# A change to a kernel

A Trainium2 kernel in Tile for eight cores. Each change is traced through the code before it is run; then its result is given, and at the end why.

## The inputs

From the reference program:

~~~python
kernel_name = 'mk_sandwich_d1_jaxref_r4_2ba063'
~~~

The reference program's inputs, by name, type and shape, before any split over the cores:

~~~text
L0_attn_x: bfloat16 [16, 512, 256]
L0_attn_wq: bfloat16 [256, 256]
L0_attn_w_down: bfloat16 [256, 128]
L0_attn_wk_up: bfloat16 [128, 256]
L0_attn_wv_up: bfloat16 [128, 256]
L0_attn_wo: bfloat16 [256, 256]
L0_ffn_w1_w: bfloat16 [1024, 256]
L0_ffn_w1_s: bfloat16 [1024]
L0_ffn_w2_w: bfloat16 [1024, 256]
L0_ffn_w2_s: bfloat16 [1024]
L0_ffn_h1_w: bfloat16 [1024, 1024]
L0_ffn_h1_s: bfloat16 [1024]
L0_ffn_h2_w: bfloat16 [1024, 1024]
L0_ffn_h2_s: bfloat16 [1024]
L0_ffn_w3_w: bfloat16 [256, 1024]
L0_ffn_w3_s: bfloat16 [256]
~~~

## The kernel

This version passes the check below.

~~~python
import numpy as np
import ml_dtypes
from concourse import mybir
import concourse.bass as bass
from concourse.masks import make_identity
AF = mybir.ActivationFunctionType
ALU = mybir.AluOpType
BF = mybir.dt.bfloat16
F32 = mybir.dt.float32
EPS = 1e-5
SYNC = mybir.DependencyInfo(mybir.DependencyClass.Sync, mybir.DependencyReason.DATA)
NOSYNC = mybir.DependencyInfo(mybir.DependencyClass.NoSync, mybir.DependencyReason.DATA)
def input_shard_spec():
    return {"L0_attn_x": (("core_a", "core_b", "hbm"), None, None)}
def rope_tables():
    inv = 1.0 / 10000.0 ** (np.arange(0, 16, 2, dtype=np.float32) / 16)
    ang = np.outer(np.arange(512, dtype=np.float32), inv)
    f = np.arange(128)
    cos = np.cos(ang)[:, (f % 16) // 2].T
    sin = np.sin(ang)[:, (f % 16) // 2].T * np.where(f % 2 == 0, -1.0, 1.0)[:, None]
    return np.stack([cos, sin], axis=1).astype(np.float32).astype(ml_dtypes.bfloat16)
def kernel(tc, ins, outs):
    nc = tc.nc
    out = outs[0]
    from contextlib import ExitStack
    with ExitStack() as st:
        cst = st.enter_context(tc.tile_pool(name="cst", bufs=1))
        wk = st.enter_context(tc.tile_pool(name="wk", bufs=2))
        psS = st.enter_context(tc.tile_pool(name="psS", bufs=1, space=bass.MemoryType.PSUM))
        psO = st.enter_context(tc.tile_pool(name="psO", bufs=1, space=bass.MemoryType.PSUM))
        psM = st.enter_context(tc.tile_pool(name="psM", bufs=3, space=bass.MemoryType.PSUM))
        def mm(name="mm"):
            return psM.tile([128, 512], F32, name=name, tag="mm")
        ident = cst.tile([128, 128], BF, name="ident")
        make_identity(nc, ident[:])
        mhalf = cst.tile([128, 4], F32, name="mhalf")
        nc.vector.memset(mhalf[:], -0.5)
        epst = cst.tile([128, 1], F32, name="epst")
        nc.vector.memset(epst[:], EPS)
        onesp = cst.tile([128, 8, 32], BF, name="onesp")
        nc.vector.memset(onesp[:], 0.0)
        for r in range(8):
            nc.vector.memset(onesp[:, r, r:32:8], 1.0)
        mL = cst.tile([128, 128], BF, name="mL")
        nc.vector.memset(mL[:, 0:64], 0.0)
        nc.vector.memset(mL[:, 64:128], 1.0)
        wz = cst.tile([128, 512], BF, name="wz")
        nc.gpsimd.memset(wz[:], 0.0)
        mR = cst.tile([128, 64], BF, name="mR")
        nc.vector.memset(mR[:], -1e30)
        vp = [cst.tile([128, 4, 16, 32], BF, name=f"vp{b}") for b in range(2)]
        for b in range(2):
            nc.vector.memset(vp[b][:], 0.0)
        nc.scalar.preload_act_table(AF.Sqrt)
        x = [[cst.tile([128, 2, 256], BF, name=f"x{b}{q}") for q in range(2)] for b in range(2)]
        xin = ins["L0_attn_x"]
        for b in range(2):
            for q in range(2):
                nc.sync.dma_start(out=x[b][q][:], in_=xin[b, 256 * q:256 * q + 256, :].rearrange("(t p) f -> p t f", p=128))
        wd = cst.tile([128, 2, 128], BF, name="wd")
        nc.scalar.dma_start(out=wd[:], in_=ins["L0_attn_w_down"][:, :].rearrange("(c p) o -> p c o", p=128))
        wq = cst.tile([128, 2, 256], BF, name="wq")
        nc.scalar.dma_start(out=wq[:], in_=ins["L0_attn_wq"][:, :].rearrange("(c p) o -> p c o", p=128))
        wku = cst.tile([128, 256], BF, name="wku")
        nc.scalar.dma_start(out=wku[:], in_=ins["L0_attn_wk_up"][:, :])
        rt = cst.tile([128, 2, 512], BF, name="rt")
        rtab = nc.inline_tensor(rope_tables(), name="rope_tab")
        nc.scalar.dma_start(out=rt[:], in_=rtab[:, :, :])
        wvu = cst.tile([128, 256], BF, name="wvu")
        nc.sync.dma_start(out=wvu[:], in_=ins["L0_attn_wv_up"][:, :])
        sel = cst.tile([128, 4, 128], BF, name="sel")
        r_, c_ = np.arange(128)[:, None], np.arange(128)[None, :]
        stab = np.stack([(r_ == 32 * (c_ // 32) + 4 * ((c_ // 16) % 2) + blk) for blk in range(4)], axis=1)
        stab = nc.inline_tensor(stab.astype(np.float32).astype(ml_dtypes.bfloat16), name="sel_tab")
        nc.sync.dma_start(out=sel[:], in_=stab[:, :, :])
        par = cst.tile([128, 2], F32, name="par")
        ptab = nc.inline_tensor(
            np.stack([((np.arange(128) // 16) % 2 == e).astype(np.float32) for e in (0, 1)], axis=1), name="par_tab")
        nc.sync.dma_start(out=par[:], in_=ptab[:, :])
        wo = cst.tile([128, 2, 256], BF, name="wo")
        nc.sync.dma_start(out=wo[:], in_=ins["L0_attn_wo"][:, :].rearrange("(c p) o -> p c o", p=128))
        def bcast(name, n):
            t = cst.tile([128, n], BF, name=name + "_b")
            nc.sync.dma_start(out=t[:], in_=ins[name][:].unsqueeze(0).broadcast_to([128, n]))
            return t
        srow = cst.tile([32, 128], BF, name="srow")
        scol = cst.tile([128, 32], F32, name="scol")
        hs1 = cst.tile([128, 8], F32, name="hs1")
        cs12 = cst.tile([128, 8], F32, name="cs12")
        def scales():
            pt = psM.tile([128, 32], BF, name="pt", tag="mm")
            nc.tensor.transpose(pt[:], srow[:], ident[0:32, 0:32])
            nc.vector.tensor_copy(scol[:], pt[:])
            nc.vector.tensor_scalar(hs1[:], scol[:, 0:8], 0.5, None, op0=ALU.mult)
            nc.vector.tensor_tensor(cs12[:], hs1[:], scol[:, 8:16], op=ALU.mult)
        def loadT(name, ci, o):
            t = cst.tile([128, ci, o], BF, name=name + "T")
            nc.sync.dma_start_transpose(t[:], ins[name][:, :])
            return t
        w1r = loadT("L0_ffn_w1_w", 2, 1024)
        w2r = loadT("L0_ffn_w2_w", 2, 1024)
        for i, nm in enumerate(("w1", "w2", "h1", "h2")):
            nc.sync.dma_start(out=srow[8 * i:8 * i + 8, :], in_=ins[f"L0_ffn_{nm}_s"][:].rearrange("(m p) -> m p", p=128))
        h1T = loadT("L0_ffn_h1_w", 8, 1024)
        s3b = bcast("L0_ffn_w3_s", 256)
        h2T = loadT("L0_ffn_h2_w", 8, 1024)
        w3r = loadT("L0_ffn_w3_w", 8, 256)
        h1s, h2s = scol[:, 16:24], scol[:, 24:32]
        w1T, w2T, w3T = w1r, w2r, w3r
        def fold3(c):
            nc.gpsimd.tensor_tensor(w3T[:, c, :], w3r[:, c, :], s3b[:], op=ALU.mult)
        class Op:
            __slots__ = ("eng", "cost", "fn", "deps", "acq", "rel", "prio", "fin", "seq", "at")
        ops = []
        def op(eng, cost, fn, deps=(), acq=(), rel=(), prio=0, at=0):
            o = Op()
            o.eng, o.cost, o.fn, o.deps, o.acq, o.rel, o.prio, o.fin, o.seq, o.at = eng, cost, fn, list(deps), list(acq), list(rel), prio, None, len(ops), at
            ops.append(o)
            return o
        ACT_BIAS = 400
        POOLS = {"f1": 1, "mm": 3, "S": 1, "po": 1, "P": 3}
        class Clock:
            TICK, BASE = 3413.3, 8500
            def __init__(self):
                self.count, self.streak = {}, {}
            def rate(self, k):
                if k not in self.streak:
                    self.streak[k] = self.streak.get(k - 1, 0) + 1 if self.count.get(k - 1, 0) >= 3060 else 0
                return {0: 0.8333, 1: 0.4167}.get(self.streak[k], 0.5128)
            def run(self, t, ns, commit):
                cols = ns / 0.5137
                a = t + self.BASE
                counts = {}
                while cols > 0:
                    k = int(a // self.TICK)
                    for z in range(max(self.streak, default=k - 1) + 1, k):
                        self.rate(z)
                    r = self.rate(k)
                    room = (k + 1) * self.TICK - a
                    n = min(cols, room / r)
                    if commit:
                        self.count[k] = self.count.get(k, 0) + n
                    cols -= n
                    a += n * r + 1e-3
                return a - self.BASE
        def schedule():
            clock = Clock()
            free = {"PE": 0, "ACT": 0, "DVE": 0, "POOL": 0}
            relt = {p: [] for p in POOLS}
            held = {}
            pending = list(ops)
            done = set()
            while pending:
                cands = {}
                for o in pending:
                    if any(d.fin is None for d in o.deps):
                        continue
                    best = None
                    for e, c in (o.eng if isinstance(o.eng, tuple) else ((o.eng, o.cost),)):
                        t = max(free[e], o.at)
                        for d in o.deps:
                            t = max(t, d.fin + (60 if d.eng == e else 170))
                        z = t + c + (ACT_BIAS if e == "ACT" else 0)
                        if best is None or z < best[0]:
                            best = (z, t, e, c)
                    _, t, eng, cost = best
                    ok = True
                    need = {}
                    for p in o.acq:
                        k = len(relt[p]) + need.get(p, 0)
                        need[p] = need.get(p, 0) + 1
                        if k >= POOLS[p]:
                            r = relt[p][k - POOLS[p]] if k - POOLS[p] < len(relt[p]) else None
                            if r is None:
                                ok = False
                                break
                            t = max(t, r + 170)
                    if ok:
                        cands.setdefault(eng, []).append((t, o, eng, cost))
                assert cands, [(o.eng, o.seq) for o in pending][:5]
                best = None
                for e, l in cands.items():
                    t0 = min(c[0] for c in l)
                    pick = min(((c[1].prio, c[1].seq) + c for c in l if c[0] <= t0 + 80), key=lambda z: z[:3])
                    if best is None or pick[2] < best[0]:
                        best = pick[2:]
                t, o, eng, cost = best
                multi = isinstance(o.eng, tuple)
                o.eng = eng
                o.fin = clock.run(t, cost, True) if eng == "PE" else t + cost
                free[o.eng] = o.fin
                held[o] = []
                for p in o.acq:
                    held[o].append((p, len(relt[p])))
                    relt[p].append(None)
                for r in o.rel:
                    for p, k in held[r]:
                        relt[p][k] = o.fin
                pending.remove(o)
                o.fn(eng) if multi else o.fn()
        def copy_on(e, dst, src):
            nc.scalar.copy(dst, src) if e == "ACT" else nc.vector.tensor_copy(dst, src)
        def cop(act, dve, fn, deps=(), acq=(), rel=(), prio=0):
            return op((("ACT", act), ("DVE", dve)), 0, fn, deps, acq, rel, prio)
        W512 = 263
        def stats_ops(key, srcs, deps, prio, psum=False, pre=None):
            n = len(srcs)
            d = {}
            def f():
                if pre:
                    pre()
                stt = wk.tile([128, n, 6], F32, name="stt", tag=f"stt{n}", bufs=4)
                d["mv"] = wk.tile([128, n, 2], F32, name="mv", tag=f"mv{n}", bufs=4)
                d["rs"] = wk.tile([128, n], F32, name="rs", tag=f"rs{n}", bufs=4)
                for i, s_ in enumerate(srcs):
                    nc.vector.bn_stats(stt[:, i, :], s_())
                for i in range(n):
                    nc.vector.bn_aggr(d["mv"][:, i, :], stt[:, i, :])
                nc.vector.tensor_scalar(d["rs"][:], d["mv"][:, :, 1], EPS, None, op0=ALU.add)
            def g():
                nc.gpsimd.tensor_tensor(d["rs"][:], d["rs"][:], mhalf[:, 0:n], op=ALU.pow)
            o1 = op("DVE", 470 * n + 130, f, deps, prio=prio)
            o2 = op("POOL", 700, g, [o1], prio=prio)
            return d, o2
        def apply_ln(d, i, dst, src):
            nc.vector.tensor_scalar(dst, src, d["mv"][:, i, 0:1], d["rs"][:, i:i + 1], op0=ALU.subtract, op1=ALU.mult)
        wqs = cst.tile([128, 2, 256], BF, name="wqs")
        wkus = cst.tile([128, 256], BF, name="wkus")
        def swapped():
            v = lambda t, i: t.rearrange("p (n two) -> p n two", two=2)[:, :, i]
            for i in range(2):
                for c in range(2):
                    nc.gpsimd.tensor_copy(v(wqs[:, c, :], i), v(wq[:, c, :], 1 - i))
                nc.gpsimd.tensor_copy(v(wkus[:], i), v(wku[:], 1 - i))
        SUBS = [(0, 0), (1, 0), (0, 1), (1, 1)]
        xnT = {s_: cst.tile([128, 2, 256], BF, name=f"xnT{s_[0]}{s_[1]}") for s_ in SUBS}
        qT = {s_: cst.tile([128, 2, 256], BF, name=f"qT{s_[0]}{s_[1]}") for s_ in SUBS}
        kT = {s_: cst.tile([128, 2, 2, 256], BF, name=f"kT{s_[0]}{s_[1]}") for s_ in SUBS}
        latT = {s_: cst.tile([128, 256], BF, name=f"latT{s_[0]}{s_[1]}") for s_ in SUBS}
        x2 = cst.tile([128, 8, 256], F32, name="x2")
        shift = cst.tile([128, 8], F32, name="shift")
        x2T = {s_: cst.tile([128, 2, 256], BF, name=f"x2T{s_[0]}{s_[1]}") for s_ in SUBS}
        def proj(s_, prio, first=False, hold=()):
            b, q = s_
            xs = x[b][q]
            xn = []
            at = {(0, 0): 2700, (1, 0): 3500, (0, 1): 4000, (1, 1): 4500}[s_]
            if first:
                d = {}
                def st():
                    stt = wk.tile([128, 2, 6], F32, name="stt", tag="stt2", bufs=4)
                    d["mv"] = wk.tile([128, 2, 2], F32, name="mv", tag="mv2", bufs=4)
                    d["rs"] = wk.tile([128, 2], F32, name="rs", tag="rs2", bufs=4)
                    for t in range(2):
                        nc.vector.bn_stats(stt[:, t, :], xs[:, t, :])
                    for t in range(2):
                        nc.vector.bn_aggr(d["mv"][:, t, :], stt[:, t, :])
                def sq():
                    nc.scalar.activation(d["rs"][:], d["mv"][:, :, 1], AF.Sqrt, bias=epst[:])
                    nc.scalar.preload_act_table(AF.Exp)
                a0 = op("DVE", 850, st, prio=prio, at=at)
                a1 = op("ACT", 200, sq, [a0], prio=prio)
                pre = lambda: nc.vector.reciprocal(d["rs"][:], d["rs"][:])
            else:
                d, a1 = stats_ops(None, [lambda t=t: xs[:, t, :] for t in range(2)], [op("POOL", 0, lambda: None, hold, prio=prio, at=at)], prio)
                pre = lambda: None
            def ap(eng, t):
                if t == 0:
                    pre()
                xt = wk.tile([128, 256], BF, name="xn", bufs=8)
                (nc.vector if eng == "DVE" else nc.gpsimd).tensor_scalar(xt[:], xs[:, t, :], d["mv"][:, t, 0:1], d["rs"][:, t:t + 1], op0=ALU.subtract, op1=ALU.mult)
                xn.append(xt)
            alt = (("DVE", 330),) if first else (("DVE", 270), ("POOL", 1220))
            a2 = op(alt, 0, lambda eng: ap(eng, 0), [a1], prio=prio)
            a2 = op(alt, 0, lambda eng: ap(eng, 1), [a2], prio=prio)
            T = {}
            def tr():
                T["pt"] = psM.tile([128, 2, 256], BF, name="pt", tag="mm")
                for t in range(2):
                    for c in range(2):
                        nc.tensor.transpose(T["pt"][:, c, 128 * t:128 * t + 128], xn[t][:, 128 * c:128 * c + 128], ident[:])
            a3 = op("PE", 280, tr, [a2], acq=["mm"], prio=prio)
            a4 = cop(480, 340, lambda e: copy_on(e, xnT[s_][:], T["pt"][:]), [a3], rel=[a3], prio=prio)
            xT = xnT[s_]
            def lat():
                T["lat"] = mm()
                for c in range(2):
                    nc.tensor.matmul(T["lat"][:, 0:256], lhsT=wd[:, c, :], rhs=xT[:, c, :], start=(c == 0), stop=(c == 1))
            a5 = op("PE", 270, lat, [a4], acq=["mm"], prio=prio)
            a6 = cop(290, 340, lambda e: copy_on(e, latT[s_][:], T["lat"][:, 0:256]), [a5], rel=[a5], prio=prio)
            def qk(dst_name, Ws, rhs):
                T[dst_name] = []
                for W in Ws:
                    ps = mm()
                    T[dst_name].append(ps)
                    n = len(rhs())
                    for g in range(2):
                        for c, r_ in enumerate(rhs()):
                            lw = W[:, c, 128 * g:128 * g + 128] if n == 2 else W[:, 128 * g:128 * g + 128]
                            nc.tensor.matmul(ps[:, 256 * g:256 * g + 256], lhsT=lw, rhs=r_, start=(c == 0), stop=(c == n - 1))
            def rope_ops(name, dst, g0, n, deps, rel):
                tok = slice(256 * q, 256 * q + 256)
                cosb, sinb = [rt[:, i, tok].unsqueeze(1).broadcast_to([128, n, 256]) for i in range(2)]
                v = lambda t: t[:].rearrange("p (a b) -> p a b", a=2)[:, g0:g0 + n]
                R = {}
                def r1():
                    R["a"] = wk.tile([128, 2, 256], BF, name="ra", bufs=3)
                    nc.vector.tensor_tensor(R["a"][:, 0:n], v(T[name][0]), cosb, op=ALU.mult)
                def r2():
                    R["s"] = wk.tile([128, 2, 256], BF, name="sh", bufs=3)
                    nc.vector.tensor_tensor(R["s"][:, 0:n], v(T[name][1]), sinb, op=ALU.mult)
                def r3(eng):
                    (nc.vector if eng == "DVE" else nc.gpsimd).tensor_tensor(dst()[:, g0:g0 + n], R["a"][:, 0:n], R["s"][:, 0:n], op=ALU.add)
                o1 = op("DVE", 310 * n, r1, deps, prio=prio)
                o2 = op("DVE", 310 * n, r2, deps + [o1], rel=rel, prio=prio)
                return op((("DVE", 340 if n == 2 else 210),) + (() if first else (("POOL", 1110),)), 0, r3, [o2], prio=prio)
            def kr():
                if "kr" not in T:
                    T["kr"] = wk.tile([128, 2, 256], BF, name="kr")
                return T["kr"]
            def km(eng, e, g0, n):
                (nc.vector if eng == "DVE" else nc.gpsimd).tensor_scalar(kT[s_][:, e, g0:g0 + n, :], T["kr"][:, g0:g0 + n], par[:, e:e + 1], None, op0=ALU.mult)
            q1 = op("PE", 1060, lambda: qk("q", (wq, wqs), lambda: [xT[:, c, :] for c in range(2)]), [a4], acq=["mm", "mm"], prio=prio)
            kacq = ["mm"] if first else ["mm", "mm"]
            if first:
                def kk(i):
                    ps = psO.tile([128, 512], F32, name="po") if i else mm()
                    T.setdefault("k", []).append(ps)
                    for g in range(2):
                        nc.tensor.matmul(ps[:, 256 * g:256 * g + 256], lhsT=(wku, wkus)[i][:, 128 * g:128 * g + 128], rhs=latT[s_][:], start=True, stop=True)
                k0 = op("PE", 500, lambda: kk(0), [a6], acq=["mm"], prio=prio)
                k1 = op("PE", 500, lambda: kk(1), [k0], acq=["po"], prio=prio)
                rq0 = rope_ops("q", lambda: qT[s_], 0, 1, [q1], [])
                rk0 = rope_ops("k", kr, 0, 1, [k1], [])
                m0 = [op("DVE", 160, lambda e=e: km("DVE", e, 0, 1), [rk0], prio=prio) for e in range(2)]
                rq1 = rope_ops("q", lambda: qT[s_], 1, 1, [q1, m0[1]], [q1])
                rk1 = rope_ops("k", kr, 1, 1, [k1, m0[1]], [k0, k1])
                m1 = [op("DVE", 160, lambda e=e: km("DVE", e, 1, 1), [rk1], prio=prio) for e in range(2)]
                qd, kd = [rq0, rq1], [m0, m1]
            else:
                k1 = op("PE", 540, lambda: qk("k", (wku, wkus), lambda: [latT[s_][:]]), [a6], acq=["mm", "mm"], prio=prio)
                k2 = rope_ops("k", kr, 0, 2, [k1], [k1])
                k3 = [op((("DVE", 270), ("POOL", 1540)), 0, lambda eng, e=e: km(eng, e, 0, 2), [k2], prio=prio) for e in range(2)]
                q2 = rope_ops("q", lambda: qT[s_], 0, 2, [q1], [q1])
                qd, kd = [q2, q2], [k3, k3]
            def v():
                T["v"] = mm()
                for t2 in range(2):
                    nc.tensor.matmul(T["v"][:, 256 * t2:256 * t2 + 256], lhsT=latT[s_][:, 128 * t2:128 * t2 + 128], rhs=wvu[:], start=True, stop=True)
            def ve(eng):
                src = T["v"][:].rearrange("p (n e d) -> p n e d", e=2, d=16)
                for e in range(2):
                    dst = vp[b][:, 2 * q:2 * q + 2, :, 16 * e:16 * e + 16].rearrange("p t (n e) d -> p (t n) e d", e=2)[:, :, e, :]
                    copy_on(eng, dst, src[:, :, e, :])
            v1 = op("PE", 270, v, [a6], acq=["mm"], prio=prio)
            v2 = cop(720, 670, ve, [v1], rel=[v1], prio=prio + 0.1)
            return {"q": qd, "k": kd, "v": v2}
        last_exp = [None]
        def attn(s_, pr, prio):
            b, qb = s_
            T = {}
            outs_ = []
            for g in range(2):
                first_av, prev = None, None
                for e in range(2):
                    for kp in range(qb + 1):
                        diag = kp == qb
                        w = 384 if diag else 512
                        key = (g, e, kp)
                        def S(g=g, e=e, kp=kp, diag=diag, key=key):
                            Sp = psS.tile([128, 4, 512], F32, name="S")
                            T["S", key] = Sp
                            for i in range(2):
                                c0 = 128 if (diag and i == 1) else 0
                                for j in range(4):
                                    r = slice(32 * j, 32 * j + 32)
                                    nc.tensor.matmul(Sp[:, j, 256 * i:256 * i + 256 - c0],
                                                     lhsT=kT[b, kp][r, e, g, 128 * i:128 * i + 128],
                                                     rhs=qT[b, qb][r, g, c0:256], start=(i == 0 or not diag), stop=not diag, skip_group_check=True)
                                if diag:
                                    for j in range(4):
                                        r = slice(32 * j, 32 * j + 32)
                                        nc.tensor.matmul(Sp[:, j, 256 * i:256 * i + 64], lhsT=mL[r, :], rhs=mR[r, :], start=False, stop=(i == 1), skip_group_check=True)
                        def E(key=key, w=w):
                            P = wk.tile([128, 4, 512], BF, name="P", bufs=3)
                            T["P", key] = P
                            nc.scalar.activation(P[:, :, 0:w], T["S", key][:, :, 0:w], AF.Exp, scale=0.25)
                        def A(g=g, e=e, kp=kp, diag=diag, key=key):
                            P = T["P", key]
                            if e == 0 and kp == 0:
                                T["po", g] = psO.tile([128, 512], F32, name="po")
                            po = T["po", g]
                            for i in range(2):
                                kt = 2 * kp + i
                                c0 = 128 if (diag and i == 1) else 0
                                for j in range(4):
                                    nc.tensor.matmul(po[32 * j:32 * j + 32, c0:256], lhsT=vp[b][:, kt, 8 * g + 2 * j + e, :], rhs=P[:, j, 256 * i:256 * i + 256 - c0],
                                                     start=(e == 0 and kp == 0 and i == 0), stop=(e == 1 and diag and i == 1), skip_group_check=True)
                                for blk in range(c0 // 64, 4):
                                    o0 = 256 * i + 64 * blk - c0
                                    for j in range(4):
                                        nc.tensor.matmul(po[32 * j:32 * j + 32, 256:320], lhsT=onesp[:, 4 * e + blk, :], rhs=P[:, j, o0:o0 + 64],
                                                         start=False, stop=(e == 1 and diag and i == 1 and blk == 3), skip_group_check=True)
                        deps = [pr[b, kp]["k"][g][e], pr[s_]["q"][g]] + ([last_exp[0]] if last_exp[0] else [])
                        s1 = op("PE", 260 if diag else 300, S, [d for d in deps], acq=["S"], prio=prio)
                        e1 = op("ACT", 1340 if diag else 1770, E, [s1], acq=["P"], rel=[s1], prio=prio)
                        a1 = op("PE", 420 if diag else 600, A, [e1, pr[b, kp]["v"]] + ([prev] if prev else []), acq=(["po"] if first_av is None else []), rel=[e1], prio=prio + 0.05)
                        if first_av is None:
                            first_av = a1
                        prev = a1
                        outs_.append(e1)
                def rec(g=g):
                    T["rec", g] = wk.tile([128, 64], BF, name="rec")
                    with nc.allow_low_precision("softmax denominators"):
                        nc.vector.reciprocal(T["rec", g][:], T["po", g][:, 256:320])
                def sl(g=g):
                    T["bc", g] = mm("bc")
                    for blk in range(4):
                        nc.tensor.matmul(T["bc", g][:, 64 * blk:64 * blk + 64], lhsT=sel[:, blk, :], rhs=T["rec", g][:], start=True, stop=True)
                def cp(eng, g=g):
                    T["bcs", g] = wk.tile([128, 256], BF, name="bcs")
                    copy_on(eng, T["bcs", g][:], T["bc", g][:, 0:256])
                def nm(g=g):
                    if "oT" not in T:
                        T["oT"] = wk.tile([128, 2, 256], BF, name="oT")
                    nc.vector.tensor_tensor(T["oT"][:, g, :], T["po", g][:, 0:256], T["bcs", g][:], op=ALU.mult)
                r1 = op("DVE", 470, rec, [prev], prio=prio)
                r2 = op("PE", 170, sl, [r1], acq=["mm"], prio=prio)
                r3 = cop(290, 340, cp, [r2], rel=[r2], prio=prio)
                T["n", g] = op("DVE", 350, nm, [r3], rel=[first_av], prio=prio)
            T0 = 4 * b + 2 * qb
            o_prio = prio + 0.02
            def wo_():
                T["y"] = mm()
                for t in range(2):
                    for g in range(2):
                        nc.tensor.matmul(T["y"][:, 256 * t:256 * t + 256], lhsT=T["oT"][:, g, 128 * t:128 * t + 128], rhs=wo[:, g, :], start=(g == 0), stop=(g == 1))
            w1 = op("PE", 540, wo_, [T["n", 0], T["n", 1]], acq=["mm"], prio=o_prio)
            d1, p1 = stats_ops(None, [lambda t=t: T["y"][:, 256 * t:256 * t + 256] for t in range(2)], [w1], o_prio)
            def res(t):
                nc.vector.scalar_tensor_tensor(x2[:, T0 + t, :], T["y"][:, 256 * t:256 * t + 256], d1["rs"][:, t:t + 1], x[b][qb][:, t, :], op0=ALU.mult, op1=ALU.add)
                if t == 1:
                    nc.vector.tensor_tensor(shift[:, T0:T0 + 2], d1["mv"][:, :, 0], d1["rs"][:], op=ALU.mult)
            r3 = op("DVE", 360, lambda: res(0), [p1], prio=o_prio)
            r3 = [op("DVE", 430, lambda: res(1), [r3], rel=[w1], prio=o_prio)]
            d2, p2 = stats_ops(None, [lambda t=t: x2[:, T0 + t, :] for t in range(2)], r3, o_prio)
            def ap2():
                T["xn2"] = []
                for t in range(2):
                    xn = wk.tile([128, 256], BF, name="xn2", bufs=4)
                    apply_ln(d2, t, xn[:], x2[:, T0 + t, :])
                    T["xn2"].append(xn)
            r4 = op("DVE", 680, ap2, [p2], prio=o_prio)
            def tr():
                T["pt"] = psM.tile([128, 2, 256], BF, name="pt", tag="mm")
                for t in range(2):
                    for c in range(2):
                        nc.tensor.transpose(T["pt"][:, c, 128 * t:128 * t + 128], T["xn2"][t][:, 128 * c:128 * c + 128], ident[:])
            r5 = op("PE", 280, tr, [r4], acq=["mm"], prio=o_prio)
            r6 = cop(480, 340, lambda e: copy_on(e, x2T[s_][:], T["pt"][:]), [r5], rel=[r5], prio=o_prio)
            return {"exp": outs_, "x2T": r6}
        H = {}
        def htile(s_, nm):
            if (s_, nm) not in H:
                i = SUBS.index(s_)
                tag = {"h0": f"ha{i % 3}", "h1": f"hb{i % 2}", "h2": f"ha{i % 3}", "pre": f"hp{i % 2}"}[nm]
                H[s_, nm] = wk.tile([128, 8, 256], BF, name=f"{nm}_{i}", tag=tag, bufs=1)
            return H[s_, nm]
        def f1(s_, dep, prio):
            res = []
            for m in range(8):
                T = {}
                def p(k, m=m, T=T):
                    if k == 0:
                        T["A"] = mm("A")
                    for c in range(2):
                        nc.tensor.matmul(T["A"][:, 256 * k:256 * k + 256], lhsT=(w1T, w2T)[k][:, c, 128 * m:128 * m + 128], rhs=x2T[s_][:, c, :], start=(c == 0), stop=(c == 1))
                def th(m=m, T=T):
                    T["t"] = wk.tile([128, 256], BF, name="tanh", bufs=3)
                    nc.scalar.activation(T["t"][:], T["A"][:, 0:256], AF.Tanh, scale=hs1[:, m:m + 1])
                def v(m=m, T=T):
                    u = wk.tile([128, 256], BF, name="u")
                    nc.vector.scalar_tensor_tensor(u[:], T["t"][:], 1.0, T["A"][:, 0:256], op0=ALU.add, op1=ALU.mult)
                    nc.vector.scalar_tensor_tensor(htile(s_, "h0")[:, m, :], u[:], cs12[:, m:m + 1], T["A"][:, 256:512], op0=ALU.mult, op1=ALU.mult)
                a = op("PE", 265, lambda p=p: p(0), [dep], acq=["mm", "f1"], prio=prio)
                a2 = op("PE", 265, lambda p=p: p(1), [a], prio=prio)
                t = op("ACT", 360, th, [a], prio=prio)
                res.append(op("DVE", 800, v, [t, a2], rel=[a], prio=prio))
            return res
        def hu(s_, li, deps, prio, gdep=(), evac=0):
            res = []
            W, s = ((h1T, h1s), (h2T, h2s))[li]
            for u in range(4):
                T = {}
                def p(k, u=u, T=T):
                    if k == 0:
                        T["A"] = mm("A")
                    h = htile(s_, f"h{li}")
                    for z in range(4 * k, 4 * k + 4):
                        i, c = z // 8, z % 8
                        m = 2 * u + i
                        nc.tensor.matmul(T["A"][:, 256 * i:256 * i + 256], lhsT=W[:, c, 128 * m:128 * m + 128], rhs=h[:, c, :], start=(c == 0), stop=(c == 7))
                def ev(eng, u=u, T=T):
                    copy_on(eng, htile(s_, "pre")[:, 2 * u:2 * u + 2, :], T["A"][:].rearrange("p (a b) -> p a b", a=2))
                def f(u=u, T=T, pre=False):
                    for i in range(2):
                        m = 2 * u + i
                        src = htile(s_, "pre")[:, m, :] if pre else T["A"][:, 256 * i:256 * i + 256]
                        nc.scalar.activation(htile(s_, f"h{li + 1}")[:, m, :], src, AF.Gelu, scale=s[:, m:m + 1])
                a = z = op("PE", 525, lambda p=p: p(0), deps, acq=["mm"], prio=prio, at=30000)
                for k in range(1, 4):
                    z = op("PE", 525, lambda p=p, k=k: p(k), [z], prio=prio)
                if u < evac:
                    e = cop(480, 600, ev, [z], rel=[a], prio=prio)
                    res.append(op("ACT", 720, lambda f=f: f(pre=True), [e] + list(gdep), prio=prio))
                else:
                    res.append(op("ACT", 720, f, [z] + list(gdep), rel=[a], prio=prio))
            return res
        fin_prev = [None]
        def fin(s_, deps, prio, tiles=(0, 1)):
            b, qb = s_
            T0 = 4 * b + 2 * qb
            T = {}
            n = len(tiles)
            a, st_ = None, []
            first = None
            for k, t in enumerate(tiles):
                def p(k=k, t=t):
                    if k == 0:
                        T["ps"] = mm()
                    h = htile(s_, "h2")
                    for c in range(8):
                        nc.tensor.matmul(T["ps"][:, 256 * k:256 * k + 256], lhsT=h[:, c, 128 * t:128 * t + 128], rhs=w3T[:, c, :], start=(c == 0), stop=(c == 7))
                a = op("PE", 1060, p, deps + ([fin_prev[0]] if fin_prev[0] else []), acq=(["mm"] if k == 0 else []), prio=prio)
                first = first or a
                st_.append(stats_ops(None, [lambda k=k: T["ps"][:, 256 * k:256 * k + 256]], [a], prio))
            def send():
                ov = out[:, :, :].rearrange("(r b) (q t p) f -> b q t p r f", b=2, q=2, t=2)
                every = wk.tile([128, 8, 512], BF, name="every", bufs=2)
                ev = every[:, :, 0:256 * n]
                with tc.collective(replica_groups=[list(range(8))], shared_outs=[ev], sems=1) as cc:
                    (recv,) = cc.sems
                    o = wk.tile([128, 2, 256], BF, name="o")
                    for k, t in enumerate(tiles):
                        y = wk.tile([128, 256], F32, name="y")
                        d = st_[k][0]
                        nb = wk.tile([128, 1], F32, name="nb")
                        nc.vector.scalar_tensor_tensor(nb[:], d["mv"][:, 0, 0:1], d["rs"][:, 0:1], shift[:, T0 + t:T0 + t + 1], op0=ALU.mult, op1=ALU.add)
                        nc.vector.tensor_scalar(y[:], T["ps"][:, 256 * k:256 * k + 256], d["rs"][:, 0:1], nb[:], op0=ALU.mult, op1=ALU.subtract)
                        nc.vector.tensor_tensor(o[:, k, :], y[:], x2[:, T0 + t, :], op=ALU.add)
                    cc.remote_dma_broadcast_einops(ev, o[:, 0:n, :].rearrange("p t f -> p (t f)"), remote_sem=recv, repeat="R p f -> S p R f")
                    cc.wait_inc(recv, 16, acquire=[ev])
                for k, t in enumerate(tiles):
                    nc.sync.dma_start(out=ov[b, qb, t], in_=ev.rearrange("p r (t f) -> p t r f", t=n)[:, k])
            return op("DVE", 800 * n, send, [z[1] for z in st_], rel=[first], prio=prio)
        sw = op("POOL", 1, swapped, prio=-1)
        def warm():
            wps = mm("warm")
            for _ in range(9):
                nc.tensor.matmul(wps[:], lhsT=mL[:], rhs=wz[:], start=True, stop=True)
        wm = op("PE", 2400, warm, acq=["mm"], prio=-1, at=1000)
        op("POOL", 0, lambda: None, [wm], rel=[wm], prio=-1)
        pr = {}
        pr[0, 0] = proj((0, 0), 0, first=True)
        pr[1, 0] = proj((1, 0), 2)
        pr[0, 1] = proj((0, 1), 4, hold=pr[0, 0]["q"])
        pr[1, 1] = proj((1, 1), 6, hold=pr[0, 0]["q"])
        sc = op("PE", 100, scales, [pr[0, 0]["v"]], acq=["mm"], prio=9)
        sc2 = op("DVE", 300, lambda: None, [sc], rel=[sc], prio=9)
        for c in range(8):
            op("POOL", 625, lambda c=c: fold3(c), prio=50, at=30000)
        at_ = {}
        at_[0, 0] = attn((0, 0), pr, 1)
        at_[1, 0] = attn((1, 0), pr, 3)
        at_[0, 1] = attn((0, 1), pr, 5)
        at_[1, 1] = attn((1, 1), pr, 7)
        GT = op("ACT", 1283, lambda: nc.scalar.preload_act_table(AF.Gelu), [at_[1, 1]["exp"][-1]], prio=8)
        F1P, H0P, H1P, FP = (20, 21, 22, 23), (30, 31, 33, 35), (32, 34, 36, 38), (32.5, 34.5, 36.5, 38.5)
        EV = (4, 2, 0, 0)
        L = {}
        for i, s_ in enumerate(SUBS):
            L[s_, "f1"] = f1(s_, at_[s_]["x2T"], F1P[i])
        for i, s_ in enumerate(SUBS):
            after = L[SUBS[i - 2], "hu1"] if i >= 2 else []
            L[s_, "hu0"] = hu(s_, 0, L[s_, "f1"], H0P[i], gdep=[GT] + after, evac=EV[i])
            L[s_, "hu1"] = hu(s_, 1, L[s_, "hu0"], H1P[i])
            if i < 3:
                fin_prev[0] = fin(s_, L[s_, "hu1"], FP[i])
            else:
                fin(s_, L[s_, "hu1"], FP[i], (0,))
                fin(s_, L[s_, "hu1"], FP[i] + 0.1, (1,))
        ET = mybir.EngineType
        with tc.manual_schedule(engines={ET.PE, ET.Activation, ET.DVE, ET.Pool}):
            schedule()
~~~

## The check

Each version is built for the chip and then run in the instruction-level simulator with its race detector on. The run must end, and the outputs must be finite and agree with the reference within bounds. A version can fail by a data race, a semaphore race, a deadlock, NaN or inf, wrong values, a read of memory that it has not written, or a refusal by the build. The simulator fills memory that was never written with NaN and refuses most reads of bytes that still belong to an earlier tile. Tile gives a tile its slot at its first write; tiles of one tag take their slots in the order in which the code first writes them, while other ready work may be reordered; a deadlock over slots is found when the kernel is built.

## Change 1, to the kernel above

~~~diff
--- before.py
+++ after.py
@@ -117,8 +117,11 @@
             o.eng, o.cost, o.fn, o.deps, o.acq, o.rel, o.prio, o.fin, o.seq, o.at = eng, cost, fn, list(deps), list(acq), list(rel), prio, None, len(ops), at
             ops.append(o)
             return o
-        ACT_BIAS = 400
-        POOLS = {"f1": 1, "mm": 3, "S": 1, "po": 1, "P": 3}
+        PP, AP, OP = (4.3, 6.3, 4, 4.6), (0, 3, 5, 11.3), (3.32, 3.32, 8.22, 7.02)
+        F1P, H0P, H1P, FP = (20, 25.3, 34.4, 23), (30, 18.6, 33, 35), (21.9, 34.0, 37.1, 38), (32.5, 34.5, 36.5, 38.5)
+        EV = (4, 1, 0, 0)
+        ACT_BIAS = 200
+        POOLS = {"f1": 3, "mm": 3, "S": 1, "po": 1, "P": 3}
         class Clock:
             TICK, BASE = 3413.3, 8500
             def __init__(self):
@@ -356,7 +359,7 @@
             v2 = cop(720, 670, ve, [v1], rel=[v1], prio=prio + 0.1)
             return {"q": qd, "k": kd, "v": v2}
         last_exp = [None]
-        def attn(s_, pr, prio):
+        def attn(s_, pr, prio, o_prio):
             b, qb = s_
             T = {}
             outs_ = []
@@ -429,7 +432,6 @@
                 r3 = cop(290, 340, cp, [r2], rel=[r2], prio=prio)
                 T["n", g] = op("DVE", 350, nm, [r3], rel=[first_av], prio=prio)
             T0 = 4 * b + 2 * qb
-            o_prio = prio + 0.02
             def wo_():
                 T["y"] = mm()
                 for t in range(2):
@@ -531,7 +533,7 @@
                     h = htile(s_, "h2")
                     for c in range(8):
                         nc.tensor.matmul(T["ps"][:, 256 * k:256 * k + 256], lhsT=h[:, c, 128 * t:128 * t + 128], rhs=w3T[:, c, :], start=(c == 0), stop=(c == 7))
-                a = op("PE", 1060, p, deps + ([fin_prev[0]] if fin_prev[0] else []), acq=(["mm"] if k == 0 else []), prio=prio)
+                a = op("PE", 1060, p, deps + ([fin_prev[0]] if fin_prev[0] else []) + ([a] if a else []), acq=(["mm"] if k == 0 else []), prio=prio)
                 first = first or a
                 st_.append(stats_ops(None, [lambda k=k: T["ps"][:, 256 * k:256 * k + 256]], [a], prio))
             def send():
@@ -561,22 +563,20 @@
         wm = op("PE", 2400, warm, acq=["mm"], prio=-1, at=1000)
         op("POOL", 0, lambda: None, [wm], rel=[wm], prio=-1)
         pr = {}
-        pr[0, 0] = proj((0, 0), 0, first=True)
-        pr[1, 0] = proj((1, 0), 2)
-        pr[0, 1] = proj((0, 1), 4, hold=pr[0, 0]["q"])
-        pr[1, 1] = proj((1, 1), 6, hold=pr[0, 0]["q"])
+        pr[0, 0] = proj((0, 0), PP[0], first=True)
+        pr[1, 0] = proj((1, 0), PP[1])
+        pr[0, 1] = proj((0, 1), PP[2], hold=pr[0, 0]["q"])
+        pr[1, 1] = proj((1, 1), PP[3], hold=pr[0, 0]["q"])
         sc = op("PE", 100, scales, [pr[0, 0]["v"]], acq=["mm"], prio=9)
         sc2 = op("DVE", 300, lambda: None, [sc], rel=[sc], prio=9)
         for c in range(8):
             op("POOL", 625, lambda c=c: fold3(c), prio=50, at=30000)
         at_ = {}
-        at_[0, 0] = attn((0, 0), pr, 1)
-        at_[1, 0] = attn((1, 0), pr, 3)
-        at_[0, 1] = attn((0, 1), pr, 5)
-        at_[1, 1] = attn((1, 1), pr, 7)
+        at_[0, 0] = attn((0, 0), pr, AP[0], OP[0])
+        at_[1, 0] = attn((1, 0), pr, AP[1], OP[1])
+        at_[0, 1] = attn((0, 1), pr, AP[2], OP[2])
+        at_[1, 1] = attn((1, 1), pr, AP[3], OP[3])
         GT = op("ACT", 1283, lambda: nc.scalar.preload_act_table(AF.Gelu), [at_[1, 1]["exp"][-1]], prio=8)
-        F1P, H0P, H1P, FP = (20, 21, 22, 23), (30, 31, 33, 35), (32, 34, 36, 38), (32.5, 34.5, 36.5, 38.5)
-        EV = (4, 2, 0, 0)
         L = {}
         for i, s_ in enumerate(SUBS):
             L[s_, "f1"] = f1(s_, at_[s_]["x2T"], F1P[i])
~~~

### Trace

1. Hunks in order.
- Constants: priority tuples `F1P, H0P, H1P, FP` move up, and `PP, AP, OP` are new. `EV` becomes `(4, 1, 0, 0)`, `ACT_BIAS` goes 400→200, and `POOLS["f1"]` goes 1→3. PSUM tags `mm`, `S`, `po` and SBUF tags `ha*`, `hb*`, `hp*` keep their sizes.
- `attn` takes `o_prio` as an argument, and its local assignment goes.
- `fin`: the second tile's matmul op also depends on the first.
- `proj` and `attn` calls take the new priorities, and the old constant lines are removed.

2. Names. `F1P`, `H0P`, `H1P`, `FP`, `EV` and `OP` are bound in `kernel` before use. `Op` is a class and `OP` a tuple, so they are distinct. `AP` shadows nothing read in this function, because `bass.AP` is not used by bare name. All four `attn` calls pass both priorities. No operand, shape or dtype changes, so no engine rule is newly tested.

3. `fin`. Is `a` bound at the first trip? `a, st_ = None, []` gives an empty extra list at k=0. At k=1 the list is `[a]`, the first matmul op. Both tiles write one bank, `T["ps"]`: columns 0:256, then 256:512. The k=0 function creates the tile, so the new edge fixes creation before use. The second `start=True` clears bits over the bank × quadrants, as the Trainium skill's PSUM page states. Group 0 has then finished its eight matmuls, and cleared bits do not alter data. This hunk tightens the order.

4. PSUM space. `S` takes 4 banks, `po` 1 and `mm` 3, which makes 8. `"f1"` is only a counter in the Python scheduler and has no storage. With value 3, f1 may hold all three `mm` slots. Can f1 then block itself? The first matmul acquires `["mm", "f1"]`. Its tanh and `p(1)` acquire nothing, and `v` releases through `rel=[a]`. Within f1 alone the fourth trip waits for the first trip's `v`, which waits for no further slot. That closes for f1 in isolation.

5. Tile order for `mm`. `relt[p][k - POOLS[p]]` forces allocation k after the release of k-3 has been emitted, whatever the priorities. The new order therefore cannot put a first write ahead of the reader that frees its slot. `po` is protected likewise, and so are `S` and `P`.

6. hu0 with `EV[1] = 1`. For `SUBS[1]`, unit 0 is evacuated to `pre`. Units 1, 2 and 3 keep their `mm` bank until Gelu, which depends on `GT`, hence on the last exp of (1,1). `H0P[1]` is 18.6, earlier than before. Could these units hold all `mm` slots while (1,1) group 0 needs one for `sl`? That would starve `po`, then `P`, then the exp behind `GT`. The lines that oppose it: hu0 carries `at=30000` and needs all eight f1 results of `SUBS[1]` at priority 25.3. The attention ops at 11.3 win PE and ACT whenever they are ready. Once group 0 has normalised, the remaining exps need only `S` and `P`. Such a stall would surface as `assert cands` in the build. It depends on modelled times and cannot be excluded by a line.

7. SBUF tags that the scheduler does not count. `htile` gives `ha{i % 3}` with `bufs=1`, so `ha0` serves h0_0, h2_0, h0_3 and h2_3. First trip: h0_0 is written by f1 and read by hu0 of sub 0. h2_0 is written by hu1, whose deps include all of hu0, so that pair is ordered. Next is h0_3, written by `v` of f1 for sub 3, whose only input dependency is its `x2T`. Nothing ties it to `fin` of sub 0, which reads h2_0.

8. Is that edge exposed more now? Before, the f1 counter of 1 serialised 32 trips of nearly 2 us, and priority 22 put sub 2 ahead of sub 3. Now three trips overlap and `F1P[2] = 34.4` puts sub 3 ahead of sub 2. If `v` of sub 3 is emitted ahead of h2_0's first write, h2_0 waits for h0_3's readers. If it comes after that write but before `fin`, DVE waits on PE while f1 may hold all three `mm` slots that `fin` needs. Either shape can be a slot deadlock; the second is one if f1 does hold those three slots.

9. Against it: `H1P[0] = 21.9` now lies ahead of f1 of sub 3 at 23, so ready hu1 work of sub 0 goes first. `x2T` of (1,1) comes after a long chain: AV, reciprocal, selection matmul, copy, normalisation, two statistics passes and a transpose. `GT` starts directly after the last exp. By the stated costs the chain and hu1 of sub 0 end within a few microseconds of each other. `fin` at 32.5 still yields to 23. The margin is open and cannot be fixed by hand.

10. `hb` and `hp`. h1_2 reuses hb0 after h1_0. `after = L[SUBS[i - 2], "hu1"]` puts hu1 of sub 0 into the Gelu deps, which closes `hb`. `hp0` and `hp1` serve only subs 0 and 1, because `EV` is 0 for the others.

11. `proj` priorities. `PP[0] = 4.3` now exceeds `AP[0] = 0`, but `attn` deps name `pr[b, kp]["k"]`, `["q"]` and `["v"]`, so data order holds. `scales()` fills `hs1` and `cs12` before f1 reads them. It has priority 9 and depends on the first `v2`; f1 has priority 20 or later and no explicit edge. At 9 it precedes any f1 op, whose `x2T` comes after a whole attention. The table load `GT` stays after the last exp, and the Tanh trips have no edge to it, as before.

12. Weighing. Races are left to Tile's dependency tracking, and no arithmetic changes. The only credible failure is a slot deadlock, through `ha0` first and held `mm` banks second. The riskiest access is the h0_3 write. No dependency line closes it; only `H1P[0] = 21.9` and the length of the (1,1) chain keep it late. The forecast leans to a pass, because each failure needs a particular modelled order and the priorities move hu1 of sub 0 forward.

Verdict before the run: it passes the check (chance of passing: 62 in 100).

### Result

The version deadlocked.

~~~text
concourse.bass_interp.DeadlockException: Deadlock detected!
Tile A_2380 (needed by I-2381, InstMatmult from kernel.py::479) is waiting for a slot of tag 'mm' of pool 'psM' (bufs=3); all of that tag's slots are held by A_2350, A_2357, A_2364.
Tile h0_3_2371 (needed by I-2372, InstTensorScalarPtr from kernel.py::486) is waiting for a slot of tag 'ha0' of pool 'wk' (bufs=1); all of that tag's slots are held by h2_0_2297.
If the tiles on a line above must be live at the same time, raise bufs= for their tag or give some of them another tag.
Core 0, ins I-2378, InstTensorScalarPtr from kernel.py::485 deadlocked waiting for instruction I-2372, InstTensorScalarPtr from kernel.py::486 to start in instruction I-2378
Core 0, ins I-2379, InstTensorScalarPtr from kernel.py::486 deadlocked waiting for instruction I-2378, InstTensorScalarPtr from kernel.py::485 to complete in instruction I-2379
Core 0, ins I-2382, InstMatmult from kernel.py::479 deadlocked waiting for instruction I-2381, InstMatmult from kernel.py::479 to start in instruction I-2382
Core 0, ins I-2383, InstMatmult from kernel.py::479 deadlocked waiting for instruction I-2382, InstMatmult from kernel.py::479 to start in instruction I-2383
Core 0, ins I-2386, InstActivation from kernel.py::482 deadlocked waiting for instruction I-2384, InstMatmult from kernel.py::479 to complete in instruction I-2386
Core 0, ins I-2386, InstActivation from kernel.py::482 deadlocked waiting for instruction I-2382, InstMatmult from kernel.py::479 to complete in instruction I-2386
Core 0, ins I-2388, InstTensorScalarPtr from kernel.py::485 deadlocked waiting for instruction I-2378, InstTensorScalarPtr from kernel.py::485 to start in instruction I-2388
Core 0, ins I-2388, InstTensorScalarPtr from kernel.py::485 deadl
~~~

## Trying a fix

Steps 7 and 8 found it: `h0_3_2371` waits for `ha0`, held by `h2_0_2297`, while `A_2380` waits for `mm`, held by `A_2350`, `A_2357` and `A_2364`. `fin` of sub 0 cannot run to free `ha0`. Sub 3 needs its own `ha` tag.

~~~diff
--- before.py
+++ after.py
@@ -466,5 +466,5 @@
             if (s_, nm) not in H:
                 i = SUBS.index(s_)
-                tag = {"h0": f"ha{i % 3}", "h1": f"hb{i % 2}", "h2": f"ha{i % 3}", "pre": f"hp{i % 2}"}[nm]
+                tag = {"h0": f"ha{i}", "h1": f"hb{i % 2}", "h2": f"ha{i}", "pre": f"hp{i % 2}"}[nm]
                 H[s_, nm] = wk.tile([128, 8, 256], BF, name=f"{nm}_{i}", tag=tag, bufs=1)
             return H[s_, nm]
~~~

Each `ha` tag then serves one sub, and h2 follows all of its `hu0`. The Python scheduler never reads tags, so its order stays the same. The new tile costs 4 KiB per partition on about 178 KiB, under the 208 KiB usable. `hb` stays closed by `after`, and `send` serialises the earlier `fin` calls. The remaining risk is a later fault, among the last sends or collectives, that this deadlock hid; a pass is likely. Chance of passing: 84 in 100.

The patched version passed the check.

The run confirms that separate `ha` tags for subs 0 and 3 clear the deadlock, and that nothing behind it fails the check; the patched version was not run on a chip. The patch cures the fault, keeps every priority and slot count of the change, and adds no order. It gives up 4096 bytes per partition for one more tile. Of the remaining shared tags, `hb0` and `hb1` are still ordered by `after`.

## Why change 1 failed

Deciding rule, from the code and the message: a tile's first write must not be emitted ahead of the last read of the tile whose slot it needs, when that read in turn waits, through a slot or an engine's order, for that write or for work behind it. The Python scheduler counts `mm` but not `ha0`.

Before the change, `"f1": 1` likely kept the read ahead of that write through the emitted order; no dependency edge did.

On a chip. The build stops while the instructions are being ordered, so no program exists and nothing reaches a chip.

The trace in hindsight. Step 8 named this cycle; step 9 let it go with "`H1P[0] = 21.9` now lies ahead of f1 of sub 3 at 23", repeated in step 12. That was assumed to help, but writing `h2_0` early while `fin` stays at 32.5 is what fills `ha0` and leaves it unread. In the first kernel, `H1P[0] = 32` behind `F1P[3] = 23` would by itself favour the write of `h0_3`.

Step 4 is false: `v` was said to wait for "no further slot", yet its `htile(s_, "h0")` takes `ha0`. Step 5 is true of the emitted order, but an emitted release is not yet a slot freed: here the releasing reads sit in or behind a `v` that cannot finish.

Step 2's "No operand, shape or dtype changes" and step 12's "no arithmetic changes" are false too. With `EV[1]` going from 2 to 1, unit 1 of hu0 of `SUBS[1]` no longer passes through the BF tile `pre`: its Gelu reads the F32 PSUM tile directly, so one rounding to bfloat16 goes. That played no part in the deadlock. Step 6's `mm` starvation behind `GT` was not reported; its lines remain in the patched version, which passed.

To carry over. When priorities or a slot budget change in a hand-ordered Tile kernel, check each tag the scheduler does not count, whatever its `bufs`: the last reader of the tile whose slot is taken over must be emitted before the next first write, or must not wait for that write or for anything held up behind it.
